# Row-split input projections of the gated attention block: 64-row contraction halves run side by side into two PSUM banks

A Trainium2 kernel in raw Bass, reviewed for correctness before it was run.

## The reference

~~~python
import numpy as np
import jax
import jax.numpy as jnp
def _softmax(x, axis=-1):
    return jax.nn.softmax(x, axis=axis)
def _gelu(x):
    return jax.nn.gelu(x, approximate=True)
def _silu(x):
    return jax.nn.silu(x)
def _sigmoid(x):
    return jax.nn.sigmoid(x)
def _layernorm(x, axis=-1, eps=1e-05):
    m = jnp.mean(x, axis=axis, keepdims=True)
    v = jnp.var(x, axis=axis, keepdims=True)
    return (x - m) / jnp.sqrt(v + eps)
def _scatter_add(tgt, idx, src, axis=0):
    return tgt.at[idx].add(src)
def _segment_sum(src, seg, n):
    return jax.ops.segment_sum(src, seg, n)
kernel_name = 'mk_hybrid_d1_jaxref_r8_b0eea7'
def setup_inputs(seed: int=0):
    np.random.seed(seed)
    _w = jnp.asarray
    def _L0_attn_a_setup():
        import jax, jax.numpy as jnp
        import numpy as np
        B, S, D = (4, 512, 128)
        GROUP = 32
        HEAD = 128
        INNER = 256
        key = jax.random.key(seed)
        ks = jax.random.split(key, 16)
        s = 0.02
        return {'x': jax.random.normal(ks[0], (B, S, D), jnp.float32), 'Wv': jax.random.normal(ks[1], (D, INNER), jnp.float32) * s, 'bv': jnp.zeros((INNER,), jnp.float32), 'Wg': jax.random.normal(ks[2], (D, INNER), jnp.float32) * s, 'bg': jnp.zeros((INNER,), jnp.float32), 'Win': jax.random.normal(ks[3], (D, HEAD), jnp.float32) * s, 'bin_': jnp.zeros((HEAD,), jnp.float32), 'Wout': jax.random.normal(ks[4], (INNER, D), jnp.float32) * s, 'bout': jnp.zeros((D,), jnp.float32), 'g_qq': 1.0 + jax.random.normal(ks[5], (HEAD,), jnp.float32) * s, 'b_qq': jnp.zeros((HEAD,), jnp.float32), 'g_qk': 1.0 + jax.random.normal(ks[6], (HEAD,), jnp.float32) * s, 'b_qk': jnp.zeros((HEAD,), jnp.float32), 'g_lq': 1.0 + jax.random.normal(ks[7], (HEAD,), jnp.float32) * s, 'b_lq': jnp.zeros((HEAD,), jnp.float32), 'g_lk': 1.0 + jax.random.normal(ks[8], (HEAD,), jnp.float32) * s, 'b_lk': jnp.zeros((HEAD,), jnp.float32)}
    _L0_attn_a_in = _L0_attn_a_setup()
    def _L0_attn_b_setup():
        import jax, jax.numpy as jnp
        import numpy as np
        B, S, D = (2, 256, 128)
        H, P = (16, 64)
        NUM_OUT = 128
        key = jax.random.key(seed)
        ks = jax.random.split(key, 9)
        sc = 0.05
        return {'x': jax.random.normal(ks[0], (B, S, D), jnp.float32), 'q_w': jax.random.normal(ks[1], (H, P, D), jnp.float32) * sc, 'q_b': jax.random.normal(ks[2], (H, 1, P), jnp.float32) * sc, 'k_w': jax.random.normal(ks[3], (H, P, D), jnp.float32) * sc, 'k_b': jax.random.normal(ks[4], (H, 1, P), jnp.float32) * sc, 'v_w': jax.random.normal(ks[5], (H, P, D), jnp.float32) * sc, 'v_b': jax.random.normal(ks[6], (H, 1, P), jnp.float32) * sc, 'l_w': jax.random.normal(ks[7], (NUM_OUT, P * H), jnp.float32) * sc, 'l_b': jax.random.normal(ks[8], (1, NUM_OUT), jnp.float32) * sc}
    _L0_attn_b_in = _L0_attn_b_setup()
    def _L0_ffn_setup():
        import jax, jax.numpy as jnp
        import numpy as np
        K = 2
        CAP_FACTOR = 1.25
        key = jax.random.key(seed)
        ks = jax.random.split(key, 6)
        B, T, C, H, E = (8, 256, 128, 512, 8)
        return {'x': jax.random.normal(ks[0], (B, T, C), dtype=jnp.float32), 'Wr': jax.random.normal(ks[1], (C, E), dtype=jnp.float32) * 0.02, 'W1': jax.random.normal(ks[2], (E, C, H), dtype=jnp.float32) * 0.02, 'b1': jax.random.normal(ks[3], (E, H), dtype=jnp.float32) * 0.02, 'W2': jax.random.normal(ks[4], (E, H, C), dtype=jnp.float32) * 0.02, 'b2': jax.random.normal(ks[5], (E, C), dtype=jnp.float32) * 0.02}
    _L0_ffn_in = _L0_ffn_setup()
    _d = {'L0_attn_a_x': _L0_attn_a_in['x'], 'L0_attn_a_Wv': _L0_attn_a_in['Wv'], 'L0_attn_a_bv': _L0_attn_a_in['bv'], 'L0_attn_a_Wg': _L0_attn_a_in['Wg'], 'L0_attn_a_bg': _L0_attn_a_in['bg'], 'L0_attn_a_Win': _L0_attn_a_in['Win'], 'L0_attn_a_bin_': _L0_attn_a_in['bin_'], 'L0_attn_a_Wout': _L0_attn_a_in['Wout'], 'L0_attn_a_bout': _L0_attn_a_in['bout'], 'L0_attn_a_g_qq': _L0_attn_a_in['g_qq'], 'L0_attn_a_b_qq': _L0_attn_a_in['b_qq'], 'L0_attn_a_g_qk': _L0_attn_a_in['g_qk'], 'L0_attn_a_b_qk': _L0_attn_a_in['b_qk'], 'L0_attn_a_g_lq': _L0_attn_a_in['g_lq'], 'L0_attn_a_b_lq': _L0_attn_a_in['b_lq'], 'L0_attn_a_g_lk': _L0_attn_a_in['g_lk'], 'L0_attn_a_b_lk': _L0_attn_a_in['b_lk'], 'L0_attn_b_q_w': _L0_attn_b_in['q_w'], 'L0_attn_b_q_b': _L0_attn_b_in['q_b'], 'L0_attn_b_k_w': _L0_attn_b_in['k_w'], 'L0_attn_b_k_b': _L0_attn_b_in['k_b'], 'L0_attn_b_v_w': _L0_attn_b_in['v_w'], 'L0_attn_b_v_b': _L0_attn_b_in['v_b'], 'L0_attn_b_l_w': _L0_attn_b_in['l_w'], 'L0_attn_b_l_b': _L0_attn_b_in['l_b'], 'L0_ffn_Wr': _L0_ffn_in['Wr'], 'L0_ffn_W1': _L0_ffn_in['W1'], 'L0_ffn_b1': _L0_ffn_in['b1'], 'L0_ffn_W2': _L0_ffn_in['W2'], 'L0_ffn_b2': _L0_ffn_in['b2']}
    _x0 = _d['L0_attn_a_x']
    _d['L0_attn_a_x'] = jax.random.normal(jax.random.fold_in(jax.random.key(seed), 1), (4, 1024, 128), dtype=_x0.dtype)
    del _x0
    return _d
def reference(L0_attn_a_x, L0_attn_a_Wv, L0_attn_a_bv, L0_attn_a_Wg, L0_attn_a_bg, L0_attn_a_Win, L0_attn_a_bin_, L0_attn_a_Wout, L0_attn_a_bout, L0_attn_a_g_qq, L0_attn_a_b_qq, L0_attn_a_g_qk, L0_attn_a_b_qk, L0_attn_a_g_lq, L0_attn_a_b_lq, L0_attn_a_g_lk, L0_attn_a_b_lk, L0_attn_b_q_w, L0_attn_b_q_b, L0_attn_b_k_w, L0_attn_b_k_b, L0_attn_b_v_w, L0_attn_b_v_b, L0_attn_b_l_w, L0_attn_b_l_b, L0_ffn_Wr, L0_ffn_W1, L0_ffn_b1, L0_ffn_W2, L0_ffn_b2):
    def _L0_attn_a_ref(x, Wv, bv, Wg, bg, Win, bin_, Wout, bout, g_qq, b_qq, g_qk, b_qk, g_lq, b_lq, g_lk, b_lk):
        import jax, jax.numpy as jnp
        import numpy as np
        B, S, D = (4, 512, 128)
        GROUP = 32
        HEAD = 128
        INNER = 256
        b, s, d = x.shape
        g = s // GROUP
        xc = x.reshape(b, g, GROUP, d)
        v = jax.nn.silu(xc @ Wv + bv)
        gate = jax.nn.silu(xc @ Wg + bg)
        x_ = jax.nn.silu(xc @ Win + bin_)
        quad_q = x_ * g_qq + b_qq
        quad_k = x_ * g_qk + b_qk
        lin_q = x_ * g_lq + b_lq
        lin_k = x_ * g_lk + b_lk
        scale = jnp.asarray(INNER ** 0.5, x.dtype)
        attn = jnp.einsum('bgns,bgms->bgnm', quad_q, quad_k) / scale
        causal_mask = jnp.triu(jnp.ones((GROUP, GROUP), bool), 1)
        attn = jnp.where(causal_mask, 0.0, attn)
        attn = jnp.square(jax.nn.relu(attn))
        v_quad = jnp.einsum('bgnm,bgme->bgne', attn, v)
        kv = jnp.einsum('bgcs,bgce->bgse', lin_k, v)
        kv = jnp.cumsum(kv, axis=1) - kv
        v_lin = jnp.einsum('bgcs,bgse->bgce', lin_q, kv)
        o = (v_quad + v_lin) * gate
        o = o @ Wout + bout
        return o.reshape(b, s, d)
    def _L0_attn_b_ref(x, q_w, q_b, k_w, k_b, v_w, v_b, l_w, l_b):
        import jax, jax.numpy as jnp
        import numpy as np
        B, S, D = (2, 256, 128)
        H, P = (16, 64)
        NUM_OUT = 128
        q = jnp.einsum('bsd,hpd->bhsp', x, q_w) + q_b
        k = jnp.einsum('bsd,hpd->bhsp', x, k_w) + k_b
        v = jnp.einsum('bsd,hpd->bhsp', x, v_w) + v_b
        scores = jnp.einsum('bhqp,bhkp->bhqk', q, k) / jnp.sqrt(jnp.float32(P))
        attn = jax.nn.softmax(scores, axis=2)
        ctx = jnp.einsum('bhqk,bhkp->bqhp', attn, v)
        concat = ctx.reshape(ctx.shape[0], ctx.shape[1], H * P)
        out = concat @ l_w.T + l_b
        return out
    def _L0_ffn_ref(x, Wr, W1, b1, W2, b2):
        import jax, jax.numpy as jnp
        import numpy as np
        K = 2
        CAP_FACTOR = 1.25
        B, T, C = x.shape
        E = Wr.shape[1]
        capacity = int(T / E * CAP_FACTOR)
        probs = jax.nn.softmax(x @ Wr, axis=-1)
        topk_probs, topk_experts = jax.lax.top_k(probs, K)
        S = T * K
        e_flat = topk_experts.reshape(B, S)
        p_flat = topk_probs.reshape(B, S)
        x_rep = jnp.repeat(x, K, axis=1)
        onehot = jax.nn.one_hot(e_flat, E, dtype=jnp.int32)
        pos_all = jnp.cumsum(onehot, axis=1) - onehot
        pos = jnp.take_along_axis(pos_all, e_flat[..., None], axis=-1)[..., 0]
        keep = pos < capacity
        pos_c = jnp.minimum(pos, capacity - 1)
        b_idx = jnp.broadcast_to(jnp.arange(B)[:, None], (B, S))
        buf = jnp.zeros((E, B, capacity, C), dtype=x.dtype)
        buf = buf.at[e_flat, b_idx, pos_c].add(x_rep * keep[..., None].astype(x.dtype))
        h = jax.nn.relu(jnp.einsum('ebnc,ech->ebnh', buf, W1) + b1[:, None, None, :])
        y = jnp.einsum('ebnh,ehc->ebnc', h, W2) + b2[:, None, None, :]
        y_tok = y[e_flat, b_idx, pos_c]
        y_tok = y_tok * keep[..., None].astype(x.dtype) * p_flat[..., None]
        out = y_tok.reshape(B, T, K, C).sum(axis=2)
        return out
    x = L0_attn_a_x
    x = x + _L0_attn_a_ref(_layernorm(x, axis=-1), L0_attn_a_Wv, L0_attn_a_bv, L0_attn_a_Wg, L0_attn_a_bg, L0_attn_a_Win, L0_attn_a_bin_, L0_attn_a_Wout, L0_attn_a_bout, L0_attn_a_g_qq, L0_attn_a_b_qq, L0_attn_a_g_qk, L0_attn_a_b_qk, L0_attn_a_g_lq, L0_attn_a_b_lq, L0_attn_a_g_lk, L0_attn_a_b_lk)
    x = x + _L0_ffn_ref(_layernorm(x, axis=-1), L0_ffn_Wr, L0_ffn_W1, L0_ffn_b1, L0_ffn_W2, L0_ffn_b2)
    x = x + _L0_attn_b_ref(_layernorm(x, axis=-1), L0_attn_b_q_w, L0_attn_b_q_b, L0_attn_b_k_w, L0_attn_b_k_b, L0_attn_b_v_w, L0_attn_b_v_b, L0_attn_b_l_w, L0_attn_b_l_b)
    x = x + _L0_ffn_ref(_layernorm(x, axis=-1), L0_ffn_Wr, L0_ffn_W1, L0_ffn_b1, L0_ffn_W2, L0_ffn_b2)
    return x
_drawn_inputs = setup_inputs
def setup_inputs(seed=0):
    import zlib
    import numpy as np
    out = dict(_drawn_inputs(seed))
    spreads = {'L0_attn_a_bv': (0.0, 0.1),
     'L0_attn_a_bg': (0.0, 0.1),
     'L0_attn_a_bin_': (0.0, 0.1),
     'L0_attn_a_bout': (0.0, 0.1),
     'L0_attn_a_b_qq': (0.0, 0.1),
     'L0_attn_a_b_qk': (0.0, 0.1),
     'L0_attn_a_b_lq': (0.0, 0.1),
     'L0_attn_a_b_lk': (0.0, 0.1)}
    factors = {}
    for name, (base, spread) in spreads.items():
        noise = np.random.default_rng([zlib.crc32(name.encode()), seed]).standard_normal(out[name].shape)
        drawn = base * np.exp(spread * noise) if base else spread * noise
        out[name] = jnp.asarray(drawn.astype(out[name].dtype))
    for name, factor in factors.items():
        out[name] = (out[name] * factor).astype(out[name].dtype)
    return out
~~~

## The kernel before

This version passed the check below.

Parts that the change does not touch are left out, as marked.

~~~python
from contextlib import ExitStack
import concourse.bass as bass
from concourse import mybir
F32 = mybir.dt.float32
F32R = mybir.dt.float32r
BF16 = mybir.dt.bfloat16
U32 = mybir.dt.uint32
I32 = mybir.dt.int32
ALU = mybir.AluOpType
ACT = mybir.ActivationFunctionType
X_AXIS = mybir.AxisListType.X
P = 128
B = 4
S = 1024
T = S // P
HALF = 512
GROUP = 32
INNER = 256
EH = INNER // P
E = 8
CAP = int(S / E * 1.25)
HID = 512
HC = HID // P
SLOTS = E * CAP
ST = SLOTS // P
HEADS = 16
HD = 64
PAIRS = HEADS // 2
EPS = 1e-5
NEWTON = 3
SKIPPED = float(4 * B * SLOTS)
WQ, WQ2, WK, WV = 0, P, 2 * P, 3 * P
def bass_hybrid(nc, x, wv, bv, wg, win, wout, bout, cols_a, wr, w1, b1, w2, b2, wqkv, bqk, bvv, wl, bl, out):
    with ExitStack() as keep:
        def sb(name, shape, dt=F32, stack=keep):
            return stack.enter_context(nc.sbuf_tensor(name, shape, dt))
        def sem(name):
            return keep.enter_context(nc.semaphore(name))
        bank = keep.enter_context(nc.psum_tensor("bank", [P, 8, HALF], F32))
        xres = sb("xres", [P, B * T, P])
        xhat = sb("xhat", [P, T, P])
        xhat_r = sb("xhat_r", [P, T, P])
        xT = sb("xT", [P, S])
        xT_r = sb("xT_r", [P, S])
        ident = sb("ident", [P, P])
        stats = sb("stats", [P, B * T, 6])
        meanvar = sb("meanvar", [P, B * T, 2])
        rstd = sb("rstd", [P, B * T])
        half_var = sb("half_var", [P, B * T])
        varp = sb("varp", [P, B * T])
        newton = sb("newton", [P, B * T])
        shift = sb("shift", [P, B * T])
        magic = sb("magic", [P, B * T], I32)
        warm = sb("warm", [P, 1])
        warmed = sem("warmed")
        w1_sb = sb("w1_sb", [P, E, HID])
        w2_sb = sb("w2_sb", [P, E, HC, P])
        b1_sb = sb("b1_sb", [P, E * HC])
        b2_sb = sb("b2_sb", [P, E])
        wr_sb = sb("wr_sb", [P, E])
        before = sb("before", [P, P], BF16)
        ones = sb("ones", [P, P], BF16)
        rev = sb("rev", [P, E])
        rowbase = sb("rowbase", [P, B, E])
        slot_no = sb("slot_no", [P, CAP])
        bl_sb = sb("bl_sb", [P, P])
        bout_sb = sb("bout_sb", [P, P])
        wl_sb = sb("wl_sb", [P, PAIRS, P])
        bqk_sb = sb("bqk_sb", [P, PAIRS, 3])
        bvv_sb = sb("bvv_sb", [P, PAIRS, P])
        wqkv_sb = sb("wqkv_sb", [P, PAIRS, 4 * P])
        xslots = nc.dram_tensor("xslots", [B * SLOTS, P], F32, kind="Internal").ap()
        owners = nc.dram_tensor("owners", [B * SLOTS, 2], F32, kind="Internal").ap()
        yslots = nc.dram_tensor("yslots", [B * SLOTS, P], F32, kind="Internal").ap()
        load_x0 = [sem("load_x00"), sem("load_x01")]
        load_x = sem("load_x")
        load_a = sem("load_a")
        load_w = sem("load_w")
        load_f = sem("load_f")
        load_r = sem("load_r")
        load_c = sem("load_c")
        a_split = sem("a_split")
        c_bias = sem("c_bias")
        consts = sem("consts")
        magic_set = sem("magic_set")
        pool_step = sem("pool_step")
        dve_step = sem("dve_step")
        zeroed = sem("zeroed")
        la_xhat, la_tr, la_xT, la_hi, la_lo = (sem(n) for n in ("la_xhat", "la_tr", "la_xT", "la_hi", "la_lo"))
        lf_xhat, lf_tr, lf_xT = (sem(n) for n in ("lf_xhat", "lf_tr", "lf_xT"))
        la_rstd, lf_rstd = sem("la_rstd"), sem("lf_rstd")
        a_bias, a_lq = sem("a_bias"), sem("a_lq")
        a_xproj, a_gproj, a_vproj, a_lktr = sem("a_xproj"), sem("a_gproj"), sem("a_vproj"), sem("a_lktr")
        a_sq, a_sl, a_kv, a_o, a_out = sem("a_sq"), sem("a_sl"), sem("a_kv"), sem("a_o"), sem("a_out")
        a_xs, a_gs, a_v, a_lkt, a_usq = sem("a_xs"), sem("a_gs"), sem("a_v"), sem("a_lkt"), sem("a_usq")
        a_feat, a_vbias, a_u, a_at = sem("a_feat"), sem("a_vbias"), sem("a_u"), sem("a_at")
        a_state, a_gated, a_res = sem("a_state"), sem("a_gated"), sem("a_res")
        f_lg, f_pos, f_str, f_h, f_y, f_ytr = (sem(n) for n in ("f_lg", "f_pos", "f_str", "f_h", "f_y", "f_ytr"))
        f_sub, f_exp, f_m, f_idx = sem("f_sub"), sem("f_exp"), sem("f_m"), sem("f_idx")
        f_kept = sem("f_kept")
        f_plc = sem("f_plc")
        f_xs, f_ha, f_ya, f_ys = (sem(n) for n in ("f_xs", "f_ha", "f_ya", "f_ys"))
        f_sc, f_ld, f_st, f_comb = (sem(n) for n in ("f_sc", "f_ld", "f_st", "f_comb"))
        f_ga = [sem("f_ga0"), sem("f_ga1")]
        f_gq = [sem(f"f_gq{q}") for q in range(4)]
        f_gb = [sem("f_gb0"), sem("f_gb1")]
        c_dup = [sem("c_dup0"), sem("c_dup1")]
        c_first, c_second = ([sem(f"{n}{h}") for h in range(2)] for n in ("c_first", "c_second"))
        c_proj, c_hi, c_pev = (sem(n) for n in ("c_proj", "c_hi", "c_pev"))
        c_low, c_high, c_phalf, g_half = sem("c_low"), sem("c_high"), sem("c_phalf"), sem("g_half")
        c_qk, c_max, c_exp, c_vs, c_av = (sem(n) for n in ("c_qk", "c_max", "c_exp", "c_vs", "c_av"))
        c_ctx = [sem("c_ctx0"), sem("c_ctx1")]
        c_out, c_res = sem("c_out"), sem("c_res")
        m_xhat, m_tr, m_xT = (sem(n) for n in ("m_xhat", "m_tr", "m_xT"))
        g_full, g_free, g_xhat, g_exp, g_chosen, g_idx = (sem(n) for n in ("g_full", "g_free", "g_xhat", "g_exp", "g_chosen", "g_idx"))
        g_sc, g_ld, g_st, g_comb = (sem(n) for n in ("g_sc", "g_ld", "g_st", "g_comb"))
        g_ga = [sem("g_ga0"), sem("g_ga1")]
        g_late = sem("g_late")
        la_warm, la_half = sem("la_warm"), sem("la_half")
        t_hi, t_lo, t_oh = sem("t_hi"), sem("t_lo"), sem("t_oh")
        t_own, t_ld, t_w, t_sum, t_res = (sem(n) for n in ("t_own", "t_ld", "t_w", "t_sum", "t_res"))
        t_rows, t_ahi, t_alo = sem("t_rows"), sem("t_ahi"), sem("t_alo")
        stored = sem("stored")
        waits = sem("waits")
        def hold(engine, s, value):
            engine.wait_ge(s, value)
            engine.sem_inc(waits, 1)
        class Steps:
            def __init__(self, engine, s):
                self.engine, self.sem, self.n = engine, s, 0
            def wait(self):
                self.engine.wait_ge(self.sem, self.n)
            def done(self, ins):
                self.n = self.n + 1
                ins.then_inc(self.sem, 1)
            def then(self, ins):
                self.done(ins)
                self.wait()
        per_row = {
            a_xproj: 2, a_gproj: 4, a_vproj: 4, a_lktr: 2, a_sq: 2, a_sl: 2, a_kv: 4, a_o: 4, a_out: 2,
            a_xs: 2, a_gs: 4, a_v: 4, a_lkt: 2, a_usq: 2, a_feat: 3, a_lq: 1, a_vbias: 4, a_u: 2, a_at: 2, a_state: T - 1,
            a_gated: 4, a_res: 2,
            f_lg: 1, f_pos: 1, f_str: 3, f_h: E, f_y: E, f_ytr: 3, f_sub: 1, f_exp: 1, f_m: 1, f_idx: 1,
            f_xs: 3, f_ha: E, f_ya: E, f_ys: 3, f_ld: 16, f_st: 16, f_comb: 2 * T,
        }
        LN_ROUTE, LN_MAIN, LN_NEXT, LN_BESIDE = 0, 5, 2, 4
        N_ROUTE, N_MAIN = T, [3 * T, 3 * T, 0, 2 * T]
        def shift_vector(v, step, c0, done, n=T):
            c = slice(c0, c0 + n)
            step.wait()
            nc.vector.scalar_tensor_tensor(out=shift[:, c], in0=meanvar[:, c, 0], scalar=-1.0, in1=rstd[:, c],
                                           op0=ALU.mult, op1=ALU.mult).then_inc(done, 1)
        def a_stats_vector(v, step, row):
            stats_vector(v, step, N_MAIN[row], row, range(T))
            aggr_vector(v, step, N_MAIN[row])
        RSTD_PIECES = 3 + 3 * NEWTON
        def rstd_piece(v, step, c0, n, i):
            c = slice(c0, c0 + n)
            y, z = rstd[:, c], newton[:, c]
            step.wait()
            if i == 0:
                step.done(nc.vector.tensor_scalar(varp[:, c], meanvar[:, c, 1], EPS, None, ALU.add))
            elif i == 1:
                step.done(nc.vector.tensor_scalar(half_var[:, c], varp[:, c], -0.5, None, ALU.mult))
                step.done(nc.vector.tensor_scalar(z.bitcast(I32), varp[:, c].bitcast(I32), 1, None, ALU.arith_shift_right))
            elif i == 2:
                step.done(nc.vector.tensor_tensor(y.bitcast(I32), magic[:, c], z.bitcast(I32), ALU.subtract))
# ... lines 168 to 224 left out
        def xT_scalar(a, row, bk):
            for h in range(2):
                c = slice(h * HALF, (h + 1) * HALF)
                a.wait_ge(la_tr, 2 * row + h + 1)
                nc.scalar.activation(xT[:, c], bank[:, bk + h, :], ACT.Copy).then_inc(la_xT, 1)
                a.wait_ge(la_xT, 2 * row + h + 1)
                nc.scalar.activation(xT_hi[:, c], xT[:, c], ACT.Copy).then_inc(la_hi, 1)
        def xT_lo_vector(v, row):
            for h in range(2):
                c = slice(h * HALF, (h + 1) * HALF)
                v.wait_ge(la_hi, 2 * row + h + 1)
                nc.vector.tensor_tensor(xT_lo[:, c], xT[:, c], xT_hi[:, c].bitcast(F32), ALU.subtract).then_inc(la_lo, 1)
        def half_turned(xh, half, bk):
            for t in range(4):
# ... lines 239 to 254 left out
        def cols(i, n=P):
            return slice(i * n, (i + 1) * n)
        stage_f = keep
        def small(name, dt=F32):
# ... lines 259 to 279 left out
        POS_A, POS_F = (5, HALF - T * E), (1, 0)
        TR = [(2, 0, 4), (3, 4, 8), (4, 8, ST)]
# ... lines 282 to 304 left out
        AHEAD = [(0, 0, 4), (1, 4, 8), (0, 8, ST)]
        TR_AHEAD = [(0, 0, 4), (1, 4, 8), (7, 8, ST)]
# ... lines 307 to 323 left out
        def experts_tensor(pe, m, beside, residual=None, turned=TR, begun=False, following=None):
# ... lines 325 to 328 left out
            def down(e):
# ... lines 330 to 339 left out
                ins.then_inc(f_y, 1)
            if not begun:
                pe.wait_ge(f_xs, 3 * m + 2)
                up(0)
# ... lines 344 to 353 left out
            beside(E)
            if following is not None:
                begin_tensor(pe, m + 1, following)
                pe.wait_ge(f_xs, 3 * (m + 2))
# ... lines 358 to 386 left out
        def first_norm_scalar(a):
            def beside(e):
                if e == E:
                    for h in range(2):
                        c = slice(h * HALF, (h + 1) * HALF)
                        a.wait_ge(m_tr, h + 1)
                        nc.scalar.activation(xT[:, c], bank[:, LN_MAIN + h, :], ACT.Copy).then_inc(m_xT, 1)
# ... lines 394 to 397 left out
        def slots_scalar(a, m, places):
            for i, (bk, lo, hi) in enumerate(places):
                a.wait_ge(f_str, 3 * m + i + 1)
                nc.scalar.activation(xsT[:, lo * P:hi * P], bank[:, bk, 0:(hi - lo) * P], ACT.Copy).then_inc(f_xs, 1)
        def slots_ahead_scalar(a, m, parts):
            for i in parts:
                bk, lo, hi = AHEAD[i]
                a.wait_ge(f_str, 3 * m + i + 1)
                nc.scalar.activation(xsT[:, lo * P:hi * P], bank[:, bk, 0:(hi - lo) * P], ACT.Copy).then_inc(f_xs, 1)
        def slots_back_scalar(a, m, places, kept_st=None):
            if kept_st:
                a.wait_ge(f_st, kept_st)
            for i, (bk, lo, hi) in enumerate(places):
                a.wait_ge(f_ytr, 3 * m + i + 1)
                nc.scalar.activation(slots_sb[:, lo:hi, :], bank[:, bk, 0:(hi - lo) * P].rearrange("p (t c) -> p t c", c=P),
# ... lines 413 to 530 left out
        def scatter_in_attention(p, m, next_row=None):
# ... lines 532 to 535 left out
            hold(p, a_lktr, 2 * r + 2)
            scatter(p, m, [1])
            hold(p, a_sq, 2 * r + 2)
            scatter(p, m, [2])
            for h in range(2):
                hold(p, a_sl, 2 * r + h + 1)
                scatter(p, m, [3 + h])
            for k in range(2):
                hold(p, a_kv, 4 * r + 2 * k + 1)
                scatter(p, m, [5 + k])
            for k in range(4):
                hold(p, a_o, 4 * r + k + 1)
                scatter(p, m, [7 + k])
                if k == 1 and next_row is not None:
                    bias_gpsimd(p, next_row)
            for h in range(2):
                hold(p, a_out, 2 * r + h + 1)
                scatter(p, m, [11 + h])
        def scatter_in_next(p, m):
            r = m + 3
            hold(p, a_xproj, 2 * r + 2)
            scatter(p, m, [13])
            for k in range(2):
                hold(p, a_gproj, 4 * r + 2 * k + 2)
                scatter(p, m, [14 + k])
        def beside_expert(p, i):
            hold(p, f_h, E + i + 1)
        def gather(p, step, m, b):
            hold(p, f_comb, 2 * T * m)
            step.then(nc.gpsimd.tensor_copy(row_g[:].rearrange("p k t -> p (k t)"),
                                            row_ring[:, bass.ds(b, 1), :].rearrange("p a c -> p (a c)")))
            hold(p, f_st, 16 * (m + 1))
            for q in range(4):
                for k in range(2):
                    beside_expert(p, 11 + 2 * q + k)
                    for t in (2 * q, 2 * q + 1):
                        nc.gpsimd.indirect_dma_start(out=yg[:, k, t, :], out_offset=None, in_=yslots[:, :],
                                                     in_offset=bass.IndirectOffsetOnAxis(ap=row_g[:, k, t:t + 1], axis=0),
                                                     bounds_check=B * SLOTS - 1, oob_is_err=False).then_inc(f_gq[q], 16)
        def load_slots(sp, m, b):
            hold(sp, f_st, 16 * m)
            hold(sp, f_sc, 256 * m)
            sp.dma_start(slots_sb[:], xslots[bass.ds(b * SLOTS, SLOTS), :].rearrange("(i p) c -> p i c", p=P)).then_inc(f_ld, 16)
        def store_slots(sp, m, b):
            hold(sp, f_ys, 3 * (m + 1))
            sp.dma_start(yslots[bass.ds(b * SLOTS, SLOTS), :].rearrange("(i p) c -> p i c", p=P), slots_sb[:]).then_inc(f_st, 16)
        stage_a = ExitStack()
        xhat_r1 = sb("xhat_r1", [P, T, P], stack=stage_a)
        xT_hi, xT_lo = (sb(n, [P, S], F32R, stack=stage_a) for n in ("xT_hi", "xT_lo"))
        wa_sb = sb("wa_sb", [P, P + 2 * INNER], stack=stage_a)
        wa_hi, wa_lo = (sb(n, [P, P + 2 * INNER], F32R, stack=stage_a) for n in ("wa_hi", "wa_lo"))
        WG, WVA = P, P + INNER
        wout_sb = sb("wout_sb", [P, EH, P], stack=stage_a)
        bv_sb = sb("bv_sb", [P, INNER], stack=stage_a)
        ca = sb("ca", [P, 11], stack=stage_a)
        m_quad = sb("m_quad", [P, P], stack=stage_a)
        m_lin = sb("m_lin", [P, P], stack=stage_a)
        base = sb("base", [P, S], stack=stage_a)
        qqT, qkT, lqT, lkT = (sb(n, [P, S], stack=stage_a) for n in ("qqT", "qkT", "lqT", "lkT"))
        gateT = sb("gateT", [P, EH, S], stack=stage_a)
        vact = sb("vact", [P, T, INNER], stack=stage_a)
        lk = sb("lk", [P, T, P], stack=stage_a)
        relu_m = sb("relu_m", [P, S], stack=stage_a)
        attnT = sb("attnT", [P, S], stack=stage_a)
        state = sb("state", [P, T, INNER], stack=stage_a)
        V_BANK = [6, 7, 0, 1]
        KV_BANK = [6, 6, 7, 7, 4, 4, 5]
        slots2, slots3 = (buf[:].rearrange("p t c -> p (t c)")[:, 0:SLOTS].rearrange("p (i c) -> p i c", c=P) for buf in (vact, state))
        def a_tensor(pe, row, route=None, places=None, turn=False, slots=None):
            r = row + 1
            for h in range(2):
                pe.wait_ge(la_hi, 2 * row + h + 1)
                x_hi, x_lo, o = xT_hi[:, cols(h, HALF)], xT_lo[:, cols(h, HALF)], bank[:, 1 - h, :]
                nc.tensor.matmul(o, wa_hi[:, 0:P], x_hi, start=True, stop=False)
                nc.tensor.matmul(o, wa_lo[:, 0:P], x_hi, start=False, stop=False)
                pe.wait_ge(la_lo, 2 * row + h + 1)
                nc.tensor.matmul(o, wa_hi[:, 0:P], x_lo, start=False, stop=True).then_inc(a_xproj, 1)
            def gate(e):
                c = slice(WG + e * P, WG + (e + 1) * P)
                for h in range(2):
                    x_hi, x_lo, o = xT_hi[:, cols(h, HALF)], xT_lo[:, cols(h, HALF)], bank[:, 4 - 2 * e + h, :]
                    nc.tensor.matmul(o, wa_hi[:, c], x_hi, start=True, stop=False)
                    nc.tensor.matmul(o, wa_lo[:, c], x_hi, start=False, stop=False)
                    nc.tensor.matmul(o, wa_hi[:, c], x_lo, start=False, stop=True).then_inc(a_gproj, 1)
            def values(half):
                if half == 0:
                    pe.wait_ge(a_res, 2 * r)
                else:
                    pe.wait_ge(a_xs, 2 * r + 2)
                for t in range(4 * half, 4 * half + 4):
                    x_hi, x_lo, o = xT_hi[:, cols(t)], xT_lo[:, cols(t)], bank[:, V_BANK[t // 2], cols(t % 2, INNER)]
                    nc.tensor.matmul(o, x_hi, wa_hi[:, WVA:], start=True, stop=False)
                    nc.tensor.matmul(o, x_hi, wa_lo[:, WVA:], start=False, stop=False)
                    ins = nc.tensor.matmul(o, x_lo, wa_hi[:, WVA:], start=False, stop=True)
                    if t % 2:
                        ins.then_inc(a_vproj, 1)
            gate(1)
            if places is not None:
                positions(pe, places + 1, POS_A)
            values(0)
            if places is not None:
                pe.wait_ge(f_kept, places + 1)
            gate(0)
            values(1)
            pe.wait_ge(a_gs, 4 * r + 4)
            pe.wait_ge(a_feat, 3 * r + 1)
            for t in range(T):
                ins = nc.tensor.transpose(bank[:, 4 + t // 4, cols(t % 4)], lkT[:, cols(t)], ident[:])
                if t % 4 == 3:
                    ins.then_inc(a_lktr, 1)
            pe.wait_ge(a_feat, 3 * r + 3)
            for t in range(T):
                ins = nc.tensor.matmul(bank[:, 2 + t // 4, cols(t % 4)], qkT[:, cols(t)], qqT[:, cols(t)],
                                       start=True, stop=True)
                if t % 4 == 3:
                    ins.then_inc(a_sq, 1)
            pe.wait_ge(a_lq, r + 1)
            pe.wait_ge(a_vbias, 4 * r + 4)
            for t in range(T):
                ins = nc.tensor.matmul(bank[:, t // 4, cols(t % 4)], lkT[:, cols(t)], lqT[:, cols(t)],
                                       start=True, stop=True)
                if t % 4 == 3:
                    ins.then_inc(a_sl, 1)
            pe.wait_ge(a_v, 4 * r + 4)
            pe.wait_ge(a_lkt, 2 * r + 2)
            for t in range(T - 1):
                ins = nc.tensor.matmul(bank[:, KV_BANK[t], cols(t % 2, INNER)], lk[:, t, :], vact[:, t, :],
                                       start=True, stop=True)
                if t % 2 or t == T - 2:
                    ins.then_inc(a_kv, 1)
            pe.wait_ge(a_at, 2 * r + 2)
            for e in range(EH):
                for t in range(T):
                    o = bank[:, (2 if e == 0 else 0) + t // 4, cols(t % 4)]
                    ins = nc.tensor.matmul(o, vact[:, t, cols(e)], attnT[:, cols(t)], start=True, stop=(t == 0))
                    if t > 0:
                        if e == 0:
                            pe.wait_ge(a_state, 7 * r + t)
                        ins = nc.tensor.matmul(o, state[:, t, cols(e)], lqT[:, cols(t)], start=False, stop=True)
                    if t % 4 == 3:
                        ins.then_inc(a_o, 1)
                if e == 0 and route is not None:
                    route_turn_tensor(pe, route, LN_BESIDE)
            if turn:
                pe.wait_ge(a_gated, 4 * r + 2)
                a_turn_tensor(pe, row + 1, LN_NEXT)
            if route is not None:
                pe.wait_ge(load_r, 16)
                logits_tensor(pe, route, 5)
            if slots is not None:
                pe.wait_ge(a_state, 7 * (r + 1))
                pe.wait_ge(a_gated, 4 * r + 2)
                slots_tensor(pe, slots, slots_sb, TR)
            pe.wait_ge(a_gated, 4 * r + 4)
# ... lines 690 to 695 left out
        def a_scalar(a, row, route=None, turn=False):
            r = row + 1
            for h in range(2):
                a.wait_ge(a_xproj, 2 * r + h + 1)
                nc.scalar.activation(base[:, cols(h, HALF)], bank[:, 1 - h, :], ACT.Silu, bias=ca[:, 2:3]).then_inc(a_xs, 1)
            for n, e in enumerate((1, 0)):
                for h in range(2):
                    a.wait_ge(a_gproj, 4 * r + 2 * n + h + 1)
                    nc.scalar.activation(gateT[:, e, cols(h, HALF)], bank[:, 4 - 2 * e + h, :], ACT.Silu,
                                         bias=ca[:, e:e + 1]).then_inc(a_gs, 1)
# ... lines 706 to 714 left out
            for h in range(2):
                a.wait_ge(a_u, 2 * r + h + 1)
                nc.scalar.activation(relu_m[:, cols(h, HALF)], relu_m[:, cols(h, HALF)], ACT.Square).then_inc(a_usq, 1)
            if route is not None:
                route_norm_scalar(a, route)
            if turn:
                a_rows_scalar(a, row + 1)
            if route is not None:
                route_turn_scalar(a, route, LN_BESIDE)
            if turn:
                xT_scalar(a, row + 1, LN_NEXT)
            if route is not None:
                probs_scalar(a, route + 1)
        def a_residual_vector(v, row):
# ... lines 729 to 735 left out
        def a_vector(v, step, row, route=None, places=None):
            r = row + 1
            def beside(i):
                if route is not None:
                    route_rstd_piece(v, step, route, i)
            def second(i):
# ... lines 742 to 745 left out
            else:
                a_residual_vector(v, row - 1)
            if places is not None:
                kept_vector(v, step, places + 1, POS_A)
            if route is not None:
                stats_vector(v, step, N_ROUTE, route, range(T))
                aggr_vector(v, step, N_ROUTE)
            beside(0)
            v.wait_ge(a_xs, 2 * r + 2)
            for i, (dst, c) in enumerate(((lkT, 9), (qkT, 5), (qqT, 3))):
                nc.vector.tensor_scalar(dst[:], base[:], ca[:, c:c + 1], ca[:, c + 1:c + 2], ALU.mult, ALU.add).then_inc(a_feat, 1)
                beside(1 + i)
# ... lines 758 to 806 left out
            if row == 0:
                a_stats_vector(v, step, 2)
            if route is not None:
                logits_vector(v, step, route + 1, 5)
            if row < B - 1:
                xT_lo_vector(v, row + 1)
            if route is not None:
                choose_vector(v, step, route + 1)
            if row == B - 1:
# ... lines 816 to 830 left out
        SC = [(0, 1), (2, 3)]
        CX = (4, 5)
        PJ = (6, 7)
        FIRST_PJ = (7, 6, 5, 2, 4, 5)
        STEPS = PAIRS * T
        LAST = B * STEPS - 1
        NPAIRS = B * PAIRS
        def rows(h):
            return slice(h * HD, (h + 1) * HD)
        def chunks_of(b):
            out = {13: ("xr", 0), 14: ("xr", 1), 15: ("lg", 0), 19: ("pos", 0)}
# ... lines 842 to 851 left out
        LONG = ("lg", "down")
        CHUNK = {}
# ... lines 854 to 878 left out
        def split(g):
            return g not in CHUNK and not (g - 1 in CHUNK and CHUNK[g - 1][1] in ("lg", "pos"))
        def pj_bank(g):
            if split(g):
                return bank[:, PJ[0]:PJ[0] + 2, 0:HALF // 2]
            return bank[:, PJ[0], :].rearrange("p (b c) -> p b c", c=HALF // 2)
        def project_piece(g, r, first, t):
# ... lines 886 to 888 left out
            if k < 4:
                c = (WK, WK, WQ, WQ2)[k]
                n = HALF // 2 if split(g) else HALF
                for h in range(2):
                    ins = nc.tensor.matmul(bank[rows(h), PJ[0] + t, 0:n], wqkv_sb[rows(r), row, c + h * HD:c + (h + 1) * HD],
                                           xT_c[rows(r), k % 2 * HALF + t * n:k % 2 * HALF + (t + 1) * n], start=first, stop=not first)
                return ins
            bk, i, n = (PJ[0] + t // 2, t % 2, 2) if split(g) else (PJ[0], t, 4)
            for h in range(2):
                ins = nc.tensor.matmul(bank[rows(h), bk, cols(i)], xT_c[rows(r), cols(8 * (k - 4) + 2 * t + h, HD)],
                                       wqkv_sb[rows(r), row, WV:WV + P], start=first and i == 0, stop=not first and i == n - 1)
            return ins
        def out_piece(g, r, first, t):
            pi, k = g // T - 1, g % T - 6
            bk, i, n = (PJ[0] + t // 2, t % 2, 2) if split(g) else (PJ[0], t, 4)
            for h in range(2):
                ins = nc.tensor.matmul(bank[rows(h), bk, cols(i)], ctxT[pi % 2][rows(r), cols(8 * k + 2 * t + h, HD)],
                                       wl_sb[rows(r), pi % PAIRS, :], start=first and i == 0, stop=not first and i == n - 1)
            return ins
        def pj_piece(g, r, first, t):
# ... lines 909 to 964 left out
        def context_part(pe, g, r, n, first):
            j, s = g % T, g % 2
            for h in range(2):
                ins = nc.tensor.matmul(bank[rows(h), CX[n], :], vsc[s][rows(r), rows(h)], prob[g % 3][h][rows(r), cols(n, HALF)],
                                       start=(j == 0 and first), stop=(j == T - 1 and not first))
            return ins
        def context_low(pe, g):
# ... lines 972 to 1057 left out
        def chunk_piece(pe, g, r, first, q):
# ... lines 1059 to 1072 left out
            elif kind == "lg":
                for t in (2 * q, 2 * q + 1):
                    for h in range(2):
                        ins = nc.tensor.matmul(bank[rows(h), bk, t * E:(t + 1) * E], xT_r[rows(r), cols(2 * t + h, HD)], wr_sb[rows(r), :],
                                               start=first and t == 0, stop=not first and t == T - 1)
            elif kind == "pos":
                pos = bank[:, bk, 0:T * E].rearrange("p (t e) -> p t e", e=E)
# ... lines 1080 to 1083 left out
                for t in (range(3) if q == 0 else range(3, T - 1)):
                    for c in range(2):
                        ins = nc.tensor.matmul(pos[rows(c), t + 1:T, :], ones[rows(r), rows(c)],
                                               chosen[rows(r), t:t + 1, :].to_broadcast([HD, T - 1 - t, E]),
                                               start=False, stop=not first and t == T - 2)
            elif kind == "up":
                e = i // 2
                for h in range(2):
                    ins = nc.tensor.matmul(bank[rows(h), bk, cols(q, CAP)], w1_sb[rows(r), e, cols(4 * (i % 2) + 2 * q + h, HD)],
                                           xsT[rows(r), cols(e, CAP)], start=first and q == 0, stop=not first and q == 1)
            else:
                for h in range(2):
                    ins = nc.tensor.matmul(bank[rows(h), bk, 0:CAP], w2_sb[rows(r), i, q, rows(h)], hT[rows(r), i % 2, q, :],
                                           start=first and q == 0, stop=not first and q == HC - 1)
            if last:
                ins.then_inc(g_half if first else g_full, 1)
# ... lines 1100 to 1139 left out
        def newton_vector(v, step, c0, rounds, first, n=T):
            c = slice(c0, c0 + n)
            y, z = rstd[:, c], newton[:, c]
            step.wait()
# ... lines 1144 to 1263 left out
        COMBINE = {14: (0, 0, 4), 15: (0, 4, 8), 31: (1, 0, 4), 32: (1, 4, 8)}
# ... lines 1265 to 1284 left out
        def c_tensor(pe):
# ... lines 1286 to 1297 left out
            for g in range(LAST + 1):
# ... lines 1299 to 1305 left out
                context_low(pe, g)
                if not last_read:
                    context_high(pe, g)
                if g < LAST - 1:
# ... lines 1310 to 1314 left out
                if g in CHUNK:
# ... lines 1316 to 1340 left out
                    for t in range(4):
# ... lines 1342 to 1345 left out
                        if t == whole - 1:
                            ins.then_inc(pj_done(g), 1)
                        if not long and t < pieces:
                            chunk_piece(pe, g, 0, False, t)
                elif pj and split(g):
# ... lines 1351 to 1440 left out
        def store_third(sp, h):
            hold(sp, g_comb, 2 * T * B - 4 * (1 - h))
            r = slice((B - 2) * S + h * HALF, (B - 2) * S + (h + 1) * HALF)
            sp.dma_start(out[r, :].rearrange("(t p) c -> p t c", p=P),
                         xres[:, (B - 2) * T + 4 * h:(B - 2) * T + 4 * h + 4, :]).then_inc(stored, 16)
        def first_swap(sp):
            for half, done in enumerate((c_first, c_second)):
                hold(sp, c_hi, 1 + half)
                for h in range(2):
                    sp.dma_start(kst2[0][rows(1 - h), cols(half, HALF)], kst[0][rows(h), cols(half, HALF)]).then_inc(done[h], 16)
        def c_sync(sp):
            first_swap(sp)
            store_slots(sp, 3, 2)
            for g in range(LAST + 1):
# ... lines 1455 to 1457 left out
                fb = (b - 1) % B
                slots = slice(fb * SLOTS, (fb + 1) * SLOTS)
                if s == 31:
                    if b == 0:
# ... lines 1462 to 1545 left out
        SPREAD = [(0, 0, 4), (1, 4, 8), (5, 8, ST)]
        def split_last(p, step):
            hold(p, lf_xhat, 2 * B)
            for h in range(2):
                t = slice(4 * h, 4 * h + 4)
                nc.gpsimd.tensor_copy(xh_hi[:, t, :], xhat_r[:, t, :]).then_inc(t_hi, 1)
                p.wait_ge(t_hi, h + 1)
# ... lines 1553 to 1597 left out
        TR_LAST = [(0, 0, 4), (1, 4, 7), (2, 7, ST)]
        ANSWERS = (3, 4, 5, 6)
        def answers_scalar(a, m, parts):
            a.wait_ge(t_ld, 16)
            for n in parts:
                bk, lo, hi = TR_LAST[n]
                a.wait_ge(f_ytr, 3 * m + n + 1)
                for i in range(lo, hi):
                    nc.scalar.activation(answers[:, i, 0:P], bank[:, bk, cols(i - lo)], ACT.Copy, scale=slot_owner[:, i, 1:2]).then_inc(t_ahi, 1)
        def last_experts_scalar(a, m):
# ... lines 1608 to 1610 left out
            return beside
        def answers_vector(v, parts):
            for n in parts:
                bk, lo, hi = TR_LAST[n]
                v.wait_ge(t_ahi, hi)
# ... lines 1616 to 1687 left out
        def _(sp):
            xv = x.rearrange("(t p) c -> p t c", p=P)
            for h in range(2):
                sp.dma_start(xres[:, 4 * h:4 * h + 4, :], xv[:, 4 * h:4 * h + 4, :]).then_inc(load_x0[h], 16)
            for dst, src in ((wa_sb[:, 0:P], win), (wa_sb[:, WG:WVA], wg), (wa_sb[:, WVA:], wv)):
                sp.dma_start(dst, src).then_inc(load_w, 16)
            sp.dma_start(ca[:], cols_a).then_inc(load_a, 16)
# ... lines 1695 to 1722 left out
            for h in range(2):
                if h == 0:
                    store_third(sp, 0)
                hold(sp, t_res, 2 * (h + 1))
                r = slice((B - 1) * S + h * HALF, (B - 1) * S + (h + 1) * HALF)
                sp.dma_start(out[r, :].rearrange("(t p) c -> p t c", p=P),
                             xres[:, (B - 1) * T + 4 * h:(B - 1) * T + 4 * h + 4, :]).then_inc(stored, 16)
# ... lines 1730 to 1732 left out
        def _(p):
# ... lines 1734 to 1751 left out
            for g in range(P // GROUP):
                r = slice(g * GROUP, (g + 1) * GROUP)
                step.then(nc.gpsimd.memset(m_quad[r, r], float(INNER) ** -0.5))
                if g < P // GROUP - 1:
# ... lines 1756 to 1762 left out
            p.wait_ge(a_split, 1)
            nc.gpsimd.tensor_tensor(wa_lo[:], wa_sb[:], wa_hi[:].bitcast(F32), ALU.subtract).then_inc(a_split, 1)
            p.wait_ge(load_a, 64)
            p.wait_ge(la_lo, 2)
            bias_gpsimd(p, 0)
            for slots, i in [(d, i) for d in (xslots, yslots) for i in range(B * ST // T)]:
# ... lines 1769 to 1792 left out
        def _(a):
            a.wait_ge(magic_set, 2)
            nc.scalar.activation(warm[:], warm[:], ACT.Silu).then_inc(warmed, 1)
            a.wait_ge(load_w, 48)
            nc.scalar.activation(wa_hi[:], wa_sb[:], ACT.Copy).then_inc(a_split, 1)
            a.wait_ge(la_warm, 1)
            xhat_scalar(N_MAIN[0], 0, xhat, 1, la_half)
# ... lines 1800 to 1871 left out
ZEROED = 16 * (2 * (B * ST // T) + 1)
def kernel(**inputs):
# ... lines 1874 to 1882 left out
    def pairs(c, swap):
        w, b = get(f"attn_b_{c}_w").reshape(PAIRS, 2, HD, P), get(f"attn_b_{c}_b").reshape(PAIRS, 2, HD)
        w, b = (w[:, ::-1], b[:, ::-1]) if swap else (w, b)
        return w.reshape(PAIRS, P, P).transpose(2, 0, 1), b.reshape(PAIRS, P).T
    parts = [pairs(c, swap) for c, swap in (("q", False), ("q", True), ("k", False), ("v", False))]
    wqkv = np.stack([w for w, b in parts], axis=2).reshape(P, PAIRS, 4 * P)
    bqk = np.stack([b for w, b in parts[:3]], axis=2)
    arrays = {
        "x": attn("x").reshape(B * S, P), "wv": attn("Wv"), "bv": attn("bv"), "wg": attn("Wg"), "win": attn("Win"),
# ... lines 1892 to 1898 left out
    args = {n: nc.dram_tensor("in_" + n, a.shape, mybir.dt.from_np(a.dtype), kind="ExternalInput").ap() for n, a in arrays.items()}
    result = nc.dram_tensor("out_x", (B * S, P), F32, kind="ExternalOutput").ap()
# ... lines 1901 to 1904 left out
~~~

## The change

The input projection and the two gate projections contracted over all 128 rows, one output half after the other. The new `in_rows` cuts the contraction into two 64-row groups so that both halves of the array work at once: in the first turn row group q accumulates into the bank of output half q, and in the second turn the groups swap banks and complete the sums. A new semaphore, `a_turned`, separates the turns so that two row groups never write one bank together. The three hi/lo product terms and the counts of `a_xproj` and `a_gproj` stay as they were.

~~~diff
--- before.py
+++ after.py
@@ -93,8 +93,9 @@
         a_xproj, a_gproj, a_vproj, a_lktr = sem("a_xproj"), sem("a_gproj"), sem("a_vproj"), sem("a_lktr")
         a_sq, a_sl, a_kv, a_o, a_out = sem("a_sq"), sem("a_sl"), sem("a_kv"), sem("a_o"), sem("a_out")
         a_xs, a_gs, a_v, a_lkt, a_usq = sem("a_xs"), sem("a_gs"), sem("a_v"), sem("a_lkt"), sem("a_usq")
         a_feat, a_vbias, a_u, a_at = sem("a_feat"), sem("a_vbias"), sem("a_u"), sem("a_at")
+        a_turned = sem("a_turned")
         a_state, a_gated, a_res = sem("a_state"), sem("a_gated"), sem("a_res")
         f_lg, f_pos, f_str, f_h, f_y, f_ytr = (sem(n) for n in ("f_lg", "f_pos", "f_str", "f_h", "f_y", "f_ytr"))
         f_sub, f_exp, f_m, f_idx = sem("f_sub"), sem("f_exp"), sem("f_m"), sem("f_idx")
         f_kept = sem("f_kept")
@@ -602,22 +603,29 @@
         KV_BANK = [6, 6, 7, 7, 4, 4, 5]
         slots2, slots3 = (buf[:].rearrange("p t c -> p (t c)")[:, 0:SLOTS].rearrange("p (i c) -> p i c", c=P) for buf in (vact, state))
         def a_tensor(pe, row, route=None, places=None, turn=False, slots=None):
             r = row + 1
-            for h in range(2):
-                pe.wait_ge(la_hi, 2 * row + h + 1)
-                x_hi, x_lo, o = xT_hi[:, cols(h, HALF)], xT_lo[:, cols(h, HALF)], bank[:, 1 - h, :]
-                nc.tensor.matmul(o, wa_hi[:, 0:P], x_hi, start=True, stop=False)
-                nc.tensor.matmul(o, wa_lo[:, 0:P], x_hi, start=False, stop=False)
-                pe.wait_ge(la_lo, 2 * row + h + 1)
-                nc.tensor.matmul(o, wa_hi[:, 0:P], x_lo, start=False, stop=True).then_inc(a_xproj, 1)
+            def in_rows(n, c, banks, done):
+                parts = ((wa_hi, xT_hi), (wa_lo, xT_hi), (wa_hi, xT_lo))
+                for turn_no in range(2):
+                    if turn_no:
+                        pe.wait_ge(a_turned, 3 * row + n + 1)
+                    for i, (w, xs) in enumerate(parts):
+                        if n == 0 and i == 2 and not turn_no:
+                            pe.wait_ge(la_lo, 2 * row + 2)
+                        for q in range(2):
+                            h = q ^ turn_no
+                            rr = slice(q * 64, (q + 1) * 64)
+                            ins = nc.tensor.matmul(bank[:, banks[h], :], w[rr, c], xs[rr, cols(h, HALF)],
+                                                   start=not turn_no and i == 0, stop=turn_no == 1 and i == 2)
+                            if turn_no and i == 2:
+                                ins.then_inc(done, 1)
+                    if not turn_no:
+                        ins.then_inc(a_turned, 1)
+            pe.wait_ge(la_hi, 2 * row + 2)
+            in_rows(0, slice(0, P), (1, 0), a_xproj)
             def gate(e):
-                c = slice(WG + e * P, WG + (e + 1) * P)
-                for h in range(2):
-                    x_hi, x_lo, o = xT_hi[:, cols(h, HALF)], xT_lo[:, cols(h, HALF)], bank[:, 4 - 2 * e + h, :]
-                    nc.tensor.matmul(o, wa_hi[:, c], x_hi, start=True, stop=False)
-                    nc.tensor.matmul(o, wa_lo[:, c], x_hi, start=False, stop=False)
-                    nc.tensor.matmul(o, wa_hi[:, c], x_lo, start=False, stop=True).then_inc(a_gproj, 1)
+                in_rows(2 - e, slice(WG + e * P, WG + (e + 1) * P), (4 - 2 * e, 5 - 2 * e), a_gproj)
             def values(half):
                 if half == 0:
                     pe.wait_ge(a_res, 2 * r)
                 else:
~~~

## The check

The check is the build for the chip, then a run in the instruction-level simulator with its race detector on. The run must end, and the outputs must be finite and agree with the reference within bounds. The ways it can end:

A. it passes
B. a data race: two accesses to the same memory (SBUF, PSUM or DRAM) that nothing orders, a PSUM bank conflict among them
C. a semaphore race: a wait that different increments can meet, or an increment or clear that is not ordered with a wait and can change what the wait sees
D. deadlock or hang: instructions wait on each other for ever, whether the build finds the cycle, the simulator stops, or the run times out
E. NaN or inf turns up in an output or on the way
F. wrong values: finite, but they differ from the reference by more than the check allows
G. a read of memory that was never written or still holds another tile's data, or an access out of bounds
H. the build refuses the kernel: no space, an operand or instruction that the hardware rules do not allow, or a check of the builder such as low-precision accumulation
I. the chip stops the program with an error

## The review, before the run

**Sums.** With `h = q ^ turn_no`, each bank gets rows 0–63 and rows 64–127 once for each of the three products. Each bank has one `start` (turn 0, i = 0) and one `stop` (turn 1, i = 2). The two open groups lie in different banks, so neither clears the other's written-bits. Safe.

**Row groups against each other.** In turn 0, q=0 writes `banks[0]` and q=1 writes `banks[1]`; turn 1 swaps them. The swap waits for `a_turned`, which the last matmul of turn 0 increments. The Trainium skill's TensorE page says matmuls complete in program order, so that one increment covers both groups. Safe.

**Count of `a_turned`.** It rises once per `in_rows`, three times per row, for n = 0, then `gate(1)` with n = 1, then `gate(0)` with n = 2. The waits are `3 * row + n + 1`: 1, 2, 3, then 4, 5, 6. It starts from zero and uses `row`, as `la_hi` does. No deadlock.

**Inputs.** The wait `la_hi >= 2 * row + 2` comes before everything, and `la_lo >= 2 * row + 2` before the first use of `xT_lo`. `xT_scalar` and `xT_lo_vector` produce both halves without needing this row's projection. The gates inherit these waits in PE order. Safe.

**Bank reuse.** The banks are still 1/0, 2/3 and 4/5. The guards in front of them, such as `f_kept` before `gate(0)`, are unchanged. Safe.

**Legality.** `w[rr, c]` is 64×128 at start partition 0 or 64, and `xs[rr, ...]` starts on the same partitions. The output is 512 fp32 columns, one bank. The later attention phase already uses 64-row operands at both offsets. One more semaphore is a small risk.

**Completion order against the readers: the least trusted place.** In turn 1 the loop `for q in range(2)` gives h = 1 first and h = 0 second. Both final matmuls do `ins.then_inc(done, 1)`. The first increment therefore says that half 1 is complete, and the second says the same of half 0. The old code signalled half 0 first.

ScalarE still expects the old order:
`a.wait_ge(a_xproj, 2 * r + h + 1)` followed by a read of `bank[:, 1 - h, :]`.

At row 0, r = 1:
- For h = 0, ScalarE waits for 3 and reads bank 1.
- The increment to 3 comes from q=0, h=1, which writes `banks[1]`, bank 0.
- Bank 1 is `banks[0]`. Its last matmul (q=1, h=0, i=2) makes the increment to 4.
- Nothing orders that matmul before the read. The other row group can still be writing bank 1 while ScalarE reads it.

The gates repeat this. `gate(1)` uses banks (2, 3), and the first `a_gproj` increment completes bank 3. ScalarE's first wait, `4 * r + 2 * n + h + 1` with h = 0, lets it read `4 - 2 * e + h`, bank 2, whose last matmul is still outstanding. `gate(0)` does the same with banks 5 and 4. No other wait of ScalarE covers these matmuls.

This is a TensorE write against a ScalarE read of one bank on all quadrants. The skill's PSUM page describes that pairing as a collision error on the chip. The missing term is only half of the `wa_hi`·`xT_lo` correction, so the values could stay close to the reference. The race detector should report the unordered pair first, at row 0's input projection. Both increments come from one engine in a fixed order, so this is not a semaphore race.

Reversing q in turn 1, or having ScalarE wait for both increments, would close it.

Chances: A 4%, B 88%, C 2%, D 1%, E 0.5%, F 1.5%, G 0.5%, H 2%, I 0.5%.

Forecast: B

## The result

The version failed with a data race.

~~~text
PsumBankConflict: PSUM bank conflict (core 0): Activation READ(bank) and the earlier PE WRITE(bank) both use PSUM bank 1, partitions 0-31, and nothing orders them: the earlier instruction is PE instruction #20 and engine Activation is only synchronized with PE instructions through #19. Two engines may not access one 2048-byte PSUM bank within the same 32-partition quadrant at the same time, reads included and whether or not their bytes overlap (here partitions 0-127 on PE and 0-127 on Activation): the bank is one single-ported RAM per partition and the hardware does not arbitrate. On trn2 the NEFF runs to completion and NRT reports TRAINIUM_NC_ERROR_TYPE_PSUM_COLLISION (NRT_EXEC_COMPLETED_WITH_ERR, code 1004), a colliding read can return corrupted data and a colliding Activation or DVE write is mostly dropped; measured for every pairing of a PE write, an Activation read or write and a DVE read or write in one block, clean across quadrants and across banks. Order the two with a semaphore wait, or put them on different banks. (neuron-cc's scheduler fences such pairs, in a pass concourse does not run; Tile serializes the accesses to each PSUM bank.)
Prior Instruction I-8429 :  PE Matmult out=[dt.float32@bank_set+512:[[4096, 128], [1, 512]]] in=[dt.float32r@xT_lo_set+65536:[[1024, 64], [1, 512]], dt.float32r@wa_hi_set+40960:[[640, 64], [1, 128]]] start_tensor_calc=False stop_tensor_calc=True tile_size=(64, 128) tile_position=(64, 0)  update:S[a_xproj]++1
Current Instruction I-1576 : ACT Activation wait:S[a_xproj]>=3 out=[dt.float32@base_set:[[1024, 128], [1, 512]]] in=[dt.float32@bank_set+512:[[4096, 128], [1, 512]], dt.float32@ca_set+2:[[11, 128], [1, 1]], 1, 0] func=ActivationFunctionType.Silu  update:S[a_xs]++1
~~~

## The repair

A later version passed the same check. Against the failing version:

~~~diff
--- before.py
+++ after.py
@@ -606,19 +606,19 @@
             r = row + 1
             def in_rows(n, c, banks, done):
                 parts = ((wa_hi, xT_hi), (wa_lo, xT_hi), (wa_hi, xT_lo))
                 for turn_no in range(2):
                     if turn_no:
                         pe.wait_ge(a_turned, 3 * row + n + 1)
                     for i, (w, xs) in enumerate(parts):
                         if n == 0 and i == 2 and not turn_no:
                             pe.wait_ge(la_lo, 2 * row + 2)
-                        for q in range(2):
+                        for q in ((0, 1), (1, 0))[turn_no]:
                             h = q ^ turn_no
                             rr = slice(q * 64, (q + 1) * 64)
                             ins = nc.tensor.matmul(bank[:, banks[h], :], w[rr, c], xs[rr, cols(h, HALF)],
                                                    start=not turn_no and i == 0, stop=turn_no == 1 and i == 2)
                             if turn_no and i == 2:
                                 ins.then_inc(done, 1)
                     if not turn_no:
                         ins.then_inc(a_turned, 1)
             pe.wait_ge(la_hi, 2 * row + 2)
~~~

## Why

**The fault.** `in_rows` finishes the two output halves in the opposite order to the one its reader assumes. The lines that cause it are `for q in range(2):`, `h = q ^ turn_no`, and `ins.then_inc(done, 1)` under `if turn_no and i == 2:`.

In turn 1 the loop runs q = 0, then q = 1.

- q = 0 gives h = 1. The matmul writes `banks[1]`, which is bank 0 for the input projection. Its increment is the first of the pair.
- q = 1 gives h = 0. The matmul writes `banks[0]`, bank 1. Its increment is the second.

ScalarE was not changed. It waits `a.wait_ge(a_xproj, 2 * r + h + 1)` and reads `bank[:, 1 - h, :]`. So its first wait of a row releases a read of bank 1, while the first increment says only that bank 0 is complete.

**The message.** The Activation waits for `S[a_xproj]>=3`. Since 3 = 2r + h + 1 has only the solution r = 1, h = 0, this is row 0, first half. Its input is `bank_set+512`, the first word of bank 1, since a bank holds 512 fp32 words.

The prior instruction is a matmul into the same `bank_set+512`, with `stop_tensor_calc=True` and `tile_position=(64, 0)`. Its moving operand is `xT_lo_set+65536`. With a row step of 1024 that is row 64, column 0: q = 1, h = 0, i = 2 of turn 1. It carries `update:S[a_xproj]++1`, the second increment.

The tool says that Activation is synchronized with PE only through #19, and that this matmul is #20. So the value 3 arrives one matmul too early for bank 1. The output covers partitions 0-127, so every quadrant collides.

**The gates.** The same lines serve `gate(1)` with banks (2, 3) and `gate(0)` with banks (4, 5). By the code, their first `a_gproj` increment completes bank 3 or 5, while ScalarE reads `bank[:, 4 - 2 * e + h, :]` with h = 0, bank 2 or 4. The tool message names only the input projection, so this part was not seen in the run.

**The repair.** One line changes: `for q in ((0, 1), (1, 0))[turn_no]:`. In turn 1, q = 1 now comes first, so h = 0 is completed and signalled first, then h = 1. The increments again match the order of the reads, for the projection and for both gates. This is a cure: the value ScalarE waits for now means that the bank it reads is finished. A later version with this line passed the same check.

Turn 0 keeps the order (0, 1), and `a_turned` is still raised by the last matmul of the first turn. The `a_turned` waits, the `la_hi` and `la_lo` waits, the start and stop flags and the bank tuples are unchanged by the repair, so none of them had to change.

Letting ScalarE wait for both increments before its first read would also order the pair, at the cost of a later start; not run.

**Not settled.** The lines that bring `a_xproj` to 2 before row 0 are left out; the tool's synchronization through #19 is what confirms that count. No run shows what values the failing version would have produced.

## On a chip

Harm is possible, and nothing in the failing version rules it out. The Trainium skill's PSUM page reports that a TensorE write and a ScalarE read of one bank and quadrant at the same time raise a collision error and mostly give the reader wrong data, and the tool message names the same error for trn2 and says that a colliding read can return corrupted data. Whether the two would overlap in time on a given execute of this kernel was not run.

## The review in hindsight

The review named the fault, its place and its letter. The deciding step was to write out the turn 1 order, "gives h = 1 first and h = 0 second", and to set it beside ScalarE's unchanged wait and read. The wait for 3, the read of bank 1, and the outstanding matmul with q = 1, h = 0, i = 2 that it worked out agree with the tool's two instruction lines.

It took the starting value 2 of `a_xproj` without showing where it comes from, since the lines that set it are left out; the message bore this out.

One remark is weak. It said that the values could stay close to the reference because only part of a small correction was missing. That holds at most for a read that merely comes too early. The PSUM page it cites says that colliding reads mostly return wrong data. The forecast did not depend on it.

## What to carry to other kernels

When a change reorders the work behind a counting semaphore, write down which buffer each increment now completes and compare it with the buffer each wait value releases. Equal totals do not make the reads safe if the producer finishes its pieces in another order than the consumer reads them. Look hardest at swapped or XOR-ed loop indices, where the second pass can run through the outputs backwards. For PSUM, do this per bank and quadrant, because one unfinished matmul into the bank and quadrant being read is already a conflict.
